# A change to a kernel

A Trainium2 kernel in Tile. Each change is traced through the code before it is run; then its result is given, and at the end why.

## The inputs

From the reference program:

~~~python
kernel_name = 'mk_recurrent_d1_jaxref_r4_19e06c'
def setup_inputs(seed: int=0):
    np.random.seed(seed)
    _w = jnp.asarray
    def _L0_attn_setup():
        import jax, jax.numpy as jnp
        import numpy as np
        EMBED_DIM = 256
        NUM_HEADS = 16
        CONTEXT = 250
        MAX_PERIOD = 10000.0
        HEAD_DIM = EMBED_DIM // NUM_HEADS
        def _apply_rope(q, k):
            B, H, T, D = q.shape
            ds = jnp.arange(D // 2, dtype=jnp.float32)
            freqs = jnp.exp(ds * (-np.log(MAX_PERIOD) * 2.0 / D))
            ts = jnp.arange(T, dtype=jnp.float32)
            ang = ts[:, None] * freqs[None, :]
            cos = jnp.cos(ang)
            sin = jnp.sin(ang)
            def rot(x):
                xr = x.reshape(B, H, T, D // 2, 2)
                xa, xb = (xr[..., 0], xr[..., 1])
                ya = xa * cos - xb * sin
                yb = xa * sin + xb * cos
                return jnp.stack([ya, yb], axis=-1).reshape(B, H, T, D)
            return (rot(q), rot(k))
        key = jax.random.key(seed)
        k1, k2, k3 = jax.random.split(key, 3)
        B, T = (2, 512)
        query = jax.random.normal(k1, (B, T, EMBED_DIM), jnp.float32)
        in_proj_w = jax.random.normal(k2, (3 * EMBED_DIM, EMBED_DIM), jnp.float32) * EMBED_DIM ** (-0.5)
        out_proj_w = jax.random.normal(k3, (EMBED_DIM, EMBED_DIM), jnp.float32) * EMBED_DIM ** (-0.5)
        return {'query': query, 'in_proj_w': in_proj_w, 'out_proj_w': out_proj_w}
    _L0_attn_in = _L0_attn_setup()
    def _L0_ffn_setup():
        import jax, jax.numpy as jnp
        import numpy as np
        import math
        D_IN = 256
        FEATURES = (1024, 1024, 256)
        BATCH, SEQ = (8, 512)
        def _conn_dense(kernel_bool, x):
            w = jnp.where(kernel_bool, jnp.float32(1.0), jnp.float32(-1.0))
            return x @ w
        key = jax.random.key(seed)
        kx, kk0, kk1, kk2 = jax.random.split(key, 4)
        x = jax.random.normal(kx, (BATCH, SEQ, D_IN), dtype=jnp.float32)
        k0 = jax.random.randint(kk0, (2 * D_IN, FEATURES[0]), 0, 2).astype(jnp.bool_)
        k1 = jax.random.randint(kk1, (FEATURES[0], FEATURES[1]), 0, 2).astype(jnp.bool_)
        k2 = jax.random.randint(kk2, (FEATURES[1], FEATURES[2]), 0, 2).astype(jnp.bool_)
        s0 = jnp.asarray(1.0 / math.sqrt(2 * D_IN), dtype=jnp.float32)
        s1 = jnp.asarray(1.0 / math.sqrt(FEATURES[0]), dtype=jnp.float32)
        s2 = jnp.asarray(1.0 / math.sqrt(FEATURES[1]), dtype=jnp.float32)
        return {'x': x, 'k0': k0, 'k1': k1, 'k2': k2, 's0': s0, 's1': s1, 's2': s2}
    _L0_ffn_in = _L0_ffn_setup()
    _d = {'L0_attn_query': _L0_attn_in['query'], 'L0_attn_in_proj_w': _L0_attn_in['in_proj_w'], 'L0_attn_out_proj_w': _L0_attn_in['out_proj_w'], 'L0_ffn_k0': _L0_ffn_in['k0'], 'L0_ffn_k1': _L0_ffn_in['k1'], 'L0_ffn_k2': _L0_ffn_in['k2'], 'L0_ffn_s0': _L0_ffn_in['s0'], 'L0_ffn_s1': _L0_ffn_in['s1'], 'L0_ffn_s2': _L0_ffn_in['s2']}
    _x0 = _d['L0_attn_query']
    _d['L0_attn_query'] = jax.random.normal(jax.random.fold_in(jax.random.key(seed), 1), (8, 512, 256), dtype=_x0.dtype)
    del _x0
    return _d
~~~

## The kernel

This version passes the check below.

~~~python
import heapq
import itertools
from contextlib import ExitStack
import concourse.bass as bass
import concourse.tile as tile
from concourse import mybir
from concourse.bass import ds, ts
from concourse.masks import make_identity
from concourse._compat import with_exitstack
F32 = mybir.dt.float32
F32R = mybir.dt.float32r
F16 = mybir.dt.float16
U8 = mybir.dt.uint8
AF = mybir.ActivationFunctionType
ALU = mybir.AluOpType
HEADS = 16
CONTEXT = 250
MAX_PERIOD = 10000.0
EPS = 1e-5
MASKED = -1e30
LEAST, MOST = 1e-20, 1e30
LEAST_VAR = 1e-11
X_SCALE, W1_SCALE = 2.0 ** 7, 2.0 ** -10
@with_exitstack
def tile_attention_times_gated_ffn(
    ctx: ExitStack,
    tc: tile.TileContext,
    x: bass.AP,
    x_t: bass.AP,
    w_qkv: bass.AP,
    w_o: bass.AP,
    k0: bass.AP,
    k1: bass.AP,
    k2: bass.AP,
    s: bass.AP,
    rope: bass.AP,
    out_t: bass.AP,
):
    nc = tc.nc
    P = 128
    B, T, E = x.shape
    H = HEADS
    D = E // H
    NT = T // P
    EC = E // P
    F0, F1 = k0.shape[1], k1.shape[1]
    NF0, NF1 = F0 // P, F1 // P
    SEEN = (CONTEXT + P) // 2 * 2
    WIN = 3 * P
    NG = H // 4
    assert CONTEXT <= 2 * P and D == 16 and EC == 2 and NT == 4 and NG == 4
    const = ctx.enter_context(tc.tile_pool(name="const", bufs=1))
    xpool = ctx.enter_context(tc.tile_pool(name="xpool", bufs=1))
    one = ctx.enter_context(tc.tile_pool(name="one", bufs=1))
    stacks = ctx.enter_context(tc.tile_pool(name="stacks", bufs=2))
    turned = ctx.enter_context(tc.tile_pool(name="turned", bufs=1))
    work = ctx.enter_context(tc.tile_pool(name="work", bufs=2))
    small = ctx.enter_context(tc.tile_pool(name="small", bufs=4))
    hpool = ctx.enter_context(tc.tile_pool(name="hpool", bufs=1))
    probs = ctx.enter_context(tc.tile_pool(name="probs", bufs=2))
    dram = ctx.enter_context(tc.tile_pool(name="dram", bufs=2, space=bass.MemoryType.DRAM))
    PSUM = bass.MemoryType.PSUM
    ps_s = ctx.enter_context(tc.tile_pool(name="ps_s", bufs=2, space=PSUM))
    ps_o = ctx.enter_context(tc.tile_pool(name="ps_o", bufs=1, space=PSUM))
    ps_m = ctx.enter_context(tc.tile_pool(name="ps_m", bufs=3, space=PSUM))
    xs = {}
    def load_x(b, t):
        xs[b, t] = xpool.tile([P, E], F32, tag=f"x{t}", name=f"x_{b}_{t}")
        queue = nc.scalar if b == 0 and t >= NT // 2 else nc.sync
        queue.dma_start(xs[b, t], x[b, ts(t, P), :])
    raw = ctx.enter_context(ExitStack())
    raw_pool = raw.enter_context(tc.tile_pool(name="raw", bufs=1))
    s_sb = const.tile([P, 5], F32, name="s_sb")
    first_half, second_half = s_sb[:, 3:4], s_sb[:, 4:5]
    wqkv_sb = const.tile([P, EC, 3 * E], F32, name="wqkv_sb")
    wo_sb = const.tile([P, EC, E], F32, name="wo_sb")
    rope_sb = const.tile([P, 2, T], F32, name="rope_sb")
    kb0 = raw_pool.tile([P, 2 * EC, F0], U8, name="kb0")
    kb1 = raw_pool.tile([P, NF0, F1], U8, name="kb1")
    kb2 = raw_pool.tile([P, NF1, E], U8, name="kb2")
    for t in range(NT):
        load_x(0, t)
    nc.scalar.dma_start(s_sb, s)
    for n in (1, 0, 2):
        nc.scalar.dma_start(
            wqkv_sb[:, :, ts(n, E)], w_qkv[:, ts(n, E)].rearrange("(c p) f -> p c f", p=P)
        )
    nc.sync.dma_start(kb0, k0.rearrange("(c p) f -> p c f", p=P))
    nc.sync.dma_start(rope_sb, rope.rearrange("i p t -> p i t"))
    nc.scalar.dma_start(kb1, k1.rearrange("(c p) f -> p c f", p=P))
    nc.sync.dma_start(kb2, k2.rearrange("(c p) f -> p c f", p=P))
    nc.sync.dma_start(wo_sb, w_o.rearrange("(c p) f -> p c f", p=P))
    ident = const.tile([P, P], F32, name="ident")
    make_identity(nc, ident)
    ones = const.tile([P, NT], F32, name="ones")
    nc.gpsimd.memset(ones, 1.0)
    minus_half = const.tile([P, NT], F32, name="minus_half")
    nc.gpsimd.memset(minus_half, -0.5)
    v_pad = const.tile([P, NT, H // 2, 3, D], F32, name="v_pad")
    nc.gpsimd.memset(v_pad, 1.0)
    counts = const.tile([P, 3 * B], F32, name="counts")
    moments = const.tile([P, 2, 32], F32, name="moments")
    nc.gpsimd.memset(moments, 0.0)
    w0, w1, w2 = (
        {
            p: const.tile(shape, dt, name=f"w{i}{p}_sb")
            for p, dt in (("h", F16), ("l", F32R))
        }
        for i, shape in enumerate(([P, EC, F0], [P, NF0, F1], [P, NF1, E]))
    )
    sgn = const.tile([P, 3], F32, name="sgn")
    sgnx = const.tile([P, 1], F32, name="sgnx")
    sgn2 = const.tile([P, 3], F32, name="sgn2")
    sgnn = const.tile([P, 3], F32, name="sgnn")
    scales = const.tile([P, 2], F32, name="scales")
    def signs():
        nc.vector.tensor_scalar(sgn2, s_sb[:, 0:3], 0.0, None, ALU.is_gt)
        nc.vector.tensor_scalar(sgnn, s_sb[:, 0:3], 0.0, None, ALU.is_lt)
        nc.vector.tensor_tensor(sgn, sgn2, sgnn, ALU.subtract)
        nc.vector.tensor_scalar(sgnx, sgn[:, 0:1], X_SCALE, None, ALU.mult)
        nc.vector.tensor_scalar(sgn2, sgn, 2.0 * W1_SCALE, None, ALU.mult)
        nc.vector.tensor_scalar(sgnn, sgn, -W1_SCALE, None, ALU.mult)
    def make_w0h(c):
        nc.vector.tensor_tensor(w0["h"][:, c], kb0[:, c], kb0[:, EC + c], ALU.subtract)
    def make_w0l(c):
        nc.scalar.copy(w0["l"][:, c], w0["h"][:, c])
    def make_w1(f, p, engine):
        w, k = w1[p][:, :, ts(f, P)], kb1[:, :, ts(f, P)]
        if engine is nc.scalar:
            nc.scalar.activation(w, k, AF.Identity, bias=sgnn[:, 1:2], scale=sgn2[:, 1:2])
        else:
            engine.tensor_scalar(w, k, sgn2[:, 1:2], sgnn[:, 1:2], ALU.mult, ALU.add)
    def make_w2():
        for p in "hl":
            nc.gpsimd.tensor_scalar(w2[p], kb2, 2.0, -1.0, ALU.mult, ALU.add)
        mag = small.tile([P, 3], F32, tag="mag", name="mag")
        nc.vector.tensor_tensor(mag, s_sb[:, 0:3], sgn, ALU.mult)
        nc.vector.tensor_scalar(
            mag[:, 0:1], mag[:, 0:1], 8.0 / (X_SCALE * W1_SCALE), mag[:, 1:2],
            ALU.mult, ALU.mult,
        )
        nc.vector.tensor_tensor(scales[:, 0:1], mag[:, 0:1], s_sb[:, 2:3], ALU.mult)
        nc.vector.tensor_scalar(scales[:, 1:2], scales[:, 0:1], -1.0, None, ALU.mult)
    SEQ = 42.0
    L1, L2, L3 = 0.87, 3.45, 1.87
    states = {}
    quick = set()
    def warm(count_):
        pw = ps_o.tile([P, P], F32, tag="po", name="warm")
        for n in range(count_):
            nc.tensor.matmul(pw, ident, ident, start=(n == 0), stop=(n == count_ - 1))
    def run(pieces):
        clock, count_, due = 0.0, itertools.count(), []
        def follow(at, more):
            for delay, f in more if isinstance(more, list) else ():
                heapq.heappush(due, (at + delay, next(count_), f))
        for _, cost, f in sorted(pieces, key=lambda piece: piece[0]):
            while due and due[0][0] <= clock:
                at, _, g = heapq.heappop(due)
                follow(at, g())
            more = f()
            clock += cost
            follow(clock, more)
        while due:
            at, _, g = heapq.heappop(due)
            follow(at, g())
    def stats(b):
        st = states[b] = {}
        n = 2 if b == 0 else NT
        mv = st["mv"] = moments[:, b % 2, : 3 * NT].rearrange("p (i t) -> p t i", t=NT)
        for t in range(NT):
            bn = small.tile([P, 6], F32, tag="bn", name=f"bn_{b}_{t}")
            nc.vector.bn_stats(bn, xs[b, t])
            nc.vector.bn_aggr(mv[:, t, 1:3], bn)
            if (t + 1) % n == 0:
                part = mv[:, t + 1 - n : t + 1, 0]
                nc.vector.tensor_scalar(part, mv[:, t + 1 - n : t + 1, 2], EPS, None, ALU.add)
                nc.gpsimd.tensor_tensor(part, part, minus_half[:, :n], ALU.pow)
        if b > 0:
            enough(b)
    def enough(b):
        mv = states[b]["mv"]
        nc.vector.scalar_tensor_tensor(
            mv[:, :, 2], mv[:, :, 2], LEAST_VAR, ones, ALU.is_ge, ALU.mult,
            accum_out=counts[:, 2 * B + b : 2 * B + b + 1],
        )
    raw_xT = {}
    def load_xT(b):
        raw_xT[b] = one.tile([P, EC, T], F32, tag="xT", name=f"xT_{b}")
        nc.sync.dma_start(raw_xT[b], x_t[b].rearrange("(c p) t -> p c t", p=P))
    def lay_down(b):
        turned_ = small.tile([P, 32], F32, tag="turned", name=f"moments_{b}")
        nc.vector.transpose(turned_, moments[:, b % 2])
        d = states[b]["moments"] = dram.tile([2 * NT, P], F32, tag="moments", name=f"d_{b}")
        for q in range(P // 32):
            nc.sync.dma_start(d[:, ts(q, 32)], turned_[32 * q : 32 * q + 2 * NT, :])
    def lay_over(b):
        st = states[b]
        of_all = st["of_all"] = turned.tile(
            [P, 2, T], F32, tag="mb", name=f"of_all_{b}", bufs=1
        )
        d = st["moments"].rearrange("(i t) p -> i (t p)", i=2)
        nc.sync.dma_start(of_all, d.partition_broadcast(P))
    def norm_turned(b, c):
        st = states[b]
        if c == 0:
            st["xT"] = raw_xT.pop(b)
            for p, dt in (("h", F16), ("l", F32R)):
                st["x" + p] = one.tile([P, EC, T], dt, tag="x" + p, name=f"x{p}_{b}")
        xT = st["xT"][:, c]
        for i, op in ((1, ALU.subtract), (0, ALU.mult)):
            nc.vector.tensor_tensor(xT, xT, st["of_all"][:, i], op)
        hi, lo = (st["x" + p][:, c] for p in "hl")
        def low():
            nc.vector.scalar_tensor_tensor(lo, xT, sgnx, hi, ALU.mult, ALU.subtract)
        return [(0.8, lambda: nc.scalar.mul(hi, xT, sgnx)), (1.3, low)]
    def norm(b, t):
        mv, xn = states[b]["mv"], xs[b, t]
        nc.vector.tensor_scalar(
            xn, xn, mv[:, t, 1:2], mv[:, t, 0:1], ALU.subtract, ALU.mult
        )
    def turn_x(b, t, plain=False):
        st = states[b]
        xn = xs.pop((b, t))
        if t == 0:
            st["xT"] = one.tile([P, EC, T], F32, tag="xT", name=f"xT_{b}")
            if plain:
                st["xp"] = one.tile([P, EC, T], F32, tag="xl", name=f"xp_{b}")
            else:
                for p, dt in (("h", F16), ("l", F32R)):
                    st["x" + p] = one.tile([P, EC, T], dt, tag="x" + p, name=f"x{p}_{b}")
        if not plain and t < 2:
            pt = ps_s.tile([P, 2, T], F32, tag="sc", name=f"xnT_ps_{b}_{t}")
            pt = pt[:, 0, : EC * P].rearrange("p (c q) -> p c q", c=EC)
        else:
            pt = ps_m.tile([P, EC, P], F32, tag="mm", name=f"xnT_ps_{b}_{t}")
        for c in range(EC):
            nc.tensor.transpose(pt[:, c, :], xn[:, ts(c, P)], ident)
        if plain:
            nc.vector.tensor_copy(st["xT"][:, :, ts(t, P)], pt)
            nc.scalar.mul(st["xp"][:, :, ts(t, P)], pt, sgnx)
            return
        hi, lo = (st["x" + p][:, :, ts(t, P)] for p in "hl")
        nc.scalar.copy(st["xT"][:, :, ts(t, P)], pt)
        st["parts", t] = [
            lambda: nc.scalar.mul(hi, pt, sgnx),
            lambda: nc.vector.scalar_tensor_tensor(lo, pt, sgnx, hi, ALU.mult, ALU.subtract),
        ]
        if t + 1 == NT:
            first_parts(2, 3)
    def first_parts(*tiles):
        for t in tiles:
            for f in states[0].pop(("parts", t)):
                f()
    def project_v(b, t):
        st = states[b]
        v = ps_m.tile([P, H // 2, 2, D], F32, tag="mm", name=f"v_ps_{b}_{t}")
        for c in range(EC):
            nc.tensor.matmul(
                v.rearrange("p n s d -> p (n s d)"),
                st["xT"][:, c, ts(t, P)],
                wqkv_sb[:, c, 2 * E :],
                start=(c == 0),
                stop=(c == EC - 1),
            )
        return [(0.0, lambda: nc.scalar.copy(v_pad[:, t, :, 0:3:2, :], v))]
    def project(b, what, part):
        st = states[b]
        col = E * "qk".index(what) + P * "ab".index(part)
        if b == 0 and what == "q":
            ps = ps_s.tile([P, 2, T], F32, tag="sc", name=f"{what}{part}_ps_{b}")[:, 0]
        else:
            ps = ps_m.tile([P, T], F32, tag="mm", name=f"{what}{part}_ps_{b}")
        for c in range(EC):
            nc.tensor.matmul(
                ps, wqkv_sb[:, c, ds(col, P)], st["xT"][:, c, :],
                start=(c == 0), stop=(c == EC - 1),
            )
        m = turned.tile(
            [P, 2, T], F32, tag=f"m{part}", name=f"m_{what}{part}_{b}",
            bufs=2 if part == "a" else 1,
        )
        st[what, part] = m
        hi_after, lo_after = (4.0, 5.1) if b else (7, 8.2) if what == "k" else (6, 7.2)
        def times(i):
            nc.vector.tensor_tensor(
                m[:, i], ps, rope_sb[:, i if part == "a" else 1 - i], ALU.mult
            )
        def both():
            times(0)
            times(1)
            if part == "b":
                return [
                    (1.4, lambda: rotate(b, what)),
                    (hi_after, lambda: split_hi(b, what)),
                    (lo_after, lambda: split_lo(b, what)),
                ]
        return [(1.5 if b == 0 and what + part == "qb" else 0.0, both)]
    def rotate(b, what):
        st = states[b]
        m, n = st[what, "a"], st.pop((what, "b"))
        for i, op in enumerate((ALU.subtract, ALU.add)):
            nc.gpsimd.tensor_tensor(m[:, i], m[:, i], n[:, i], op)
    def to_dram(b, what, part, tile_):
        st = states[b]
        for turn in range(2 if what == "q" else 1):
            if part == 0:
                st["dram", what, turn] = dram.tile(
                    [P, 4, T], F32, tag=f"{what}{turn}", name=f"d{what}{turn}_{b}"
                )
            nc.sync.dma_start(
                st["dram", what, turn][:, ds(2 * (part ^ turn), 2), :], tile_.bitcast(F32)
            )
    def split_hi(b, what):
        st = states[b]
        hi = st["hi"] = turned.tile([P, 2, T], F32R, tag="hi", name=f"{what}h_{b}")
        nc.scalar.copy(hi, st[what, "a"])
        to_dram(b, what, 0, hi)
    def split_lo(b, what):
        st = states[b]
        m = st.pop((what, "a"))
        lo = m.bitcast(F32R)
        nc.vector.tensor_tensor(lo, m, st["hi"].bitcast(F32), ALU.subtract)
        to_dram(b, what, 1, lo)
    def stack(b, g):
        st = states[b]
        for what in ("k0", "q0", "q1"):
            t = stacks.tile([P, T], F32R, tag=what, name=f"{what}_{b}_{g}")
            rows = st["dram", what[0], int(what[1])][32 * g : 32 * g + 32]
            nc.sync.dma_start(t.bitcast(F32), rows.rearrange("p n t -> (p n) t"))
            st[what, g] = t
    def prepare(b, plain=False):
        if b == 0 or plain:
            at = dict(stats=-40, norm=-38, x=-36, k=0, q=3, v=9.2)
            dp, dv = 1.5, 1.5
        else:
            at = dict(load=6, stats=9, down=10.5, over=12, norm=16.8, k=21.8, q=24.8, v=SEQ + 0.6)
            if b == 1:
                at.update(load=14.8, stats=12, down=17, over=18.8, norm=23, k=27, q=29)
            dp, dv = 1.5, 1.0
            at = {n: SEQ * (b - 1) + f for n, f in at.items()}
        out = [(at["stats"], 0, lambda: stats(b))]
        if "over" in at:
            out += [
                (at["load"], 0, lambda: load_xT(b)), (at["down"], 0, lambda: lay_down(b)),
                (at["over"], 0, lambda: lay_over(b)),
                (at["norm"], 0, lambda: norm_turned(b, 0)),
                (at["norm"] + 1.2, 0, lambda: norm_turned(b, 1)),
            ]
        for t in range(NT):
            if "over" not in at:
                out += [
                    (at["norm"] + t, 0, lambda t=t: norm(b, t)),
                    (at["x"] + t, 0.25, lambda t=t: turn_x(b, t, plain)),
                ]
            out.append((at["v"] + dv * t, 0.87, lambda t=t: project_v(b, t)))
        for what in "kq":
            out += [
                (at[what], 1.75, lambda w=what: project(b, w, "a")),
                (at[what] + dp, 1.75, lambda w=what: project(b, w, "b")),
            ]
        return out
    def layer(b, name, src, w, f, part=0, parts_=1, cols=slice(0, T)):
        st = states[b]
        nc_in = w["l"].shape[1]
        if f == 0 and part == 0 and cols.start == 0:
            for p, dt in (("h", F16), ("l", F32R)):
                st[name + p] = hpool.tile(
                    [P, NF0, T], dt, tag=f"{name}{p}", name=f"{name}{p}_{b}"
                )
        if part == 0:
            st["h"] = ps_m.tile([P, T], F32, tag="mm", name=f"h_ps_{b}_{f}")
        ph = st["h"][:, cols]
        of_both = [(p, c) for p in "hl" for c in range(nc_in)]
        n = len(of_both)
        for k in range(n * part // parts_, n * (part + 1) // parts_):
            p, c = of_both[k]
            nc.tensor.matmul(
                ph, w[p][:, c, ts(f, P)], st[src + p][:, c, cols],
                start=(k == 0), stop=(k == n - 1),
            )
        if part + 1 < parts_:
            return
        hi, lo = (st[name + p][:, f, cols] for p in "hl")
        def low():
            nc.vector.scalar_tensor_tensor(lo, ph, 0.0, hi, ALU.max, ALU.subtract)
        high = lambda: nc.scalar.activation(hi, ph, AF.Relu)
        return [(0.0, high), (0.6 if f + 1 < NF0 else 0.0, low)]
    def outputs(b):
        n = 1 if b + 1 < B else 2
        return [(f, ts(half, T // n)) for half in range(n) for f in range(EC)]
    def beside(b, u, tag):
        st = states[b]
        if b + 1 == B and u % 2:
            return st[tag][:, T // 2 :]
        if b + 1 == B and u == 2 and tag == "xr":
            st[tag] = turned.tile([P, 2, T], F32, tag="mb", name=f"xr_{b}_{u}", bufs=1)[:, 0]
        else:
            st[tag] = work.tile([P, T], F32, tag=tag, name=f"{tag}_{b}_{u}", bufs=1)
        return st[tag][:, : T // 2] if b + 1 == B else st[tag]
    def residual(b, u):
        f, cols = outputs(b)[u]
        xr = states[b]["xr", u] = beside(b, u, "xr")
        nc.sync.dma_start(xr, x_t[b, ts(f, P), cols])
    def last(b, u, how):
        st = states[b]
        f, cols = outputs(b)[u]
        if how == "final":
            pz = ps_s.tile([P, 2, T], F32, tag="sc", name=f"z_ps_{b}_{u}")[:, 0, : T // 2]
        else:
            pz = ps_m.tile([P, T], F32, tag="mm", name=f"z_ps_{b}_{u}")
            if b + 1 == B:
                pz = pz[:, : T // 2]
        if how == "at once":
            for c in range(NF1):
                nc.tensor.matmul(
                    pz, w2["l"][:, c, ts(f, P)].bitcast(F32), st["h2p"][:, c, cols],
                    start=(c == 0), stop=(c == NF1 - 1),
                )
        else:
            for p in "hl":
                for c in range(NF1):
                    nc.tensor.matmul(
                        pz, w2[p][:, c, ts(f, P)], st["h2" + p][:, c, cols],
                        start=(c == 0 and p == "h"), stop=(c == NF1 - 1 and p == "l"),
                    )
        if cols.start == 0:
            st["gate of", f] = outs.tile([P, T], F32, tag=f"gate{f}", name=f"gate_{b}_{f}")
        gate = st["gate", u] = st["gate of", f][:, cols]
        if how == "final":
            residual(b, u)
            den = beside(b, u, "den")
            def ends():
                nc.scalar.activation(den, pz, AF.Exp, scale=scales[:, 1:2])
                nc.scalar.activation(den, den, AF.Identity, bias=1.0)
                return [(0.0 if u == 2 else 0.88, ready)]
            def ready():
                nc.vector.reciprocal(den, den)
                nc.vector.scalar_tensor_tensor(
                    gate, pz, scales[:, 0:1], den, ALU.mult, ALU.mult
                )
            return [(0.0, ends)]
        def scale():
            nc.vector.tensor_scalar(gate, pz, scales[:, 0:1], None, ALU.mult)
            if how != "later":
                return [(7.5 if u == 0 else 11.0, lambda: gate_ready(b, u))]
        return [(0.0, scale)]
    def plain_ffn(b):
        st = states[b]
        for name, src, w in (("h1p", "xp", w0["l"]), ("h2p", "h1p", w1["l"])):
            h = st[name] = hpool.tile(
                [P, NF0, T], F32, tag=name[:2] + "l", name=f"{name}_{b}"
            )
            n = w.shape[1]
            for f in range(NF0):
                ps = ps_m.tile([P, T], F32, tag="mm", name=f"f_h_{b}_{f}")
                for c in range(n):
                    nc.tensor.matmul(
                        ps, w[:, c, ts(f, P)].bitcast(F32), st[src][:, c, :],
                        start=(c == 0), stop=(c == n - 1),
                    )
                nc.scalar.activation(h[:, f], ps, AF.Relu)
    def gate_ready(b, u):
        st = states[b]
        residual(b, u)
        gate, den = st["gate", u], beside(b, u, "den")
        nc.scalar.activation(den, gate, AF.Exp, scale=-1.0)
        width = T // 2 if b + 1 == B else T
        def add():
            nc.gpsimd.tensor_scalar(den, den, 1.0, None, ALU.add)
            return [(0.9 + 1.1 * k, lambda k=k: invert_(k)) for k in range(2)]
        def invert_(k):
            part = den[:, ts(k, width // 2)]
            nc.vector.reciprocal(part, part)
            if k == 1:
                return [(1.8, lambda: nc.gpsimd.tensor_tensor(gate, gate, den, ALU.mult))]
        return [(0.5, add)]
    HALF = NF1 * L2 / 2 + 2 * L3
    def last_at(b, u):
        if b + 1 < B:
            return SEQ * (b + 1) + 4 * L1 * (u + 1) + 2 * L3 * u
        return SEQ * b + NF0 * L1 + NT * L3 + HALF * (u // 2 + 1) - 2 * L3 + L3 * (u % 2)
    def late(b, u):
        if b + 1 == B:
            return last_at(b, 3) + L3 + 0.9 * u
        return SEQ * (b + 1) + (33.5 + 6.4 * u if b + 2 < B else 19.2 + 5.0 * u)
    def finish_ffn(b, u, how):
        quick.add(last_at(b, u))
        out = [(last_at(b, u), L3 * (2 if b + 1 < B else 1), lambda: last(b, u, how))]
        if how == "later":
            out.append((late(b, u) - 4.5, 0, lambda: gate_ready(b, u)))
        return out
    def ffn(b):
        now = SEQ * b + (NT * L3 if b == 0 else 0)
        out = []
        for f in range(NF0):
            quick.add(now)
            out.append((now, L1, lambda f=f: layer(b, "h1", "x", w0, f)))
            now += L1
            if f % 4 == 3 and b > 0:
                now += 2 * L3
        if b + 1 == B:
            for half in range(2):
                cols = ts(half, T // 2)
                for f in range(NF1):
                    quick.add(now)
                    out.append((
                        now, L2 / 2,
                        lambda f=f, cols=cols: layer(b, "h2", "h1", w1, f, cols=cols),
                    ))
                    now += L2 / 2
                now += 2 * L3
            return out
        for f in range(NF1):
            quick.add(now)
            for i in range(2):
                out.append(
                    (now, L2 / 2, lambda f=f, i=i: layer(b, "h2", "h1", w1, f, i, 2))
                )
                now += L2 / 2
        return out
    seen = [min(SEEN, T - j * P) for j in range(NT)]
    assert seen == [378, 378, 256, 128]
    cut = T - seen[0]
    whole_0, whole_1, whole_2, whole_3 = ((j, 0, n) for j, n in enumerate(seen))
    left_1, right_1 = (1, 0, cut), (1, cut, seen[1] - cut)
    steps = [
        [(0, *whole_0), (0, *left_1)],
        [(0, *right_1), (0, *whole_2)],
        [(0, *whole_3), (1, *whole_0)],
        [(1, *whole_1), (1, *whole_3)],
        [(1, *whole_2), (2, *whole_2)],
        [(2, *whole_0), (2, *left_1)],
        [(2, *right_1), (2, *whole_3), (3, *whole_3)],
        [(3, *whole_0), (3, *left_1)],
        [(3, *right_1), (3, *whole_2)],
    ]
    used = [[n for n, step_ in enumerate(steps) if g in {x[0] for x in step_}] for g in range(NG)]
    pending = []
    def once(f):
        calls = [f]
        return lambda: calls.pop()() if calls else None
    def scores(b, i):
        st = states[b]
        sc = [
            ps_s.tile([P, 2, T], F32, tag="sc", name=f"sc_{b}_{i}_{half}")
            for half in range(2)
        ]
        off = 0
        for g, j, first, n in steps[i]:
            for turn in range(2):
                for r in range(4):
                    row = slice(32 * r, 32 * r + 32)
                    nc.tensor.matmul(
                        sc[r // 2][:, r % 2, ds(off, n)],
                        st["k0", g][row, ts(j, P)],
                        st[f"q{turn}", g][row, ds(j * P + first, n)],
                        start=(turn == 0),
                        stop=(turn == 1),
                        skip_group_check=True,
                    )
            off += n
        return sc, off
    def exponentials(b, i, sc, n):
        p = probs.tile([P, 4, T], F32, tag="p", name=f"p_{b}_{i}")
        def exps():
            half_of(0)
            return [(0.3, second)]
        def half_of(half):
            nc.scalar.activation(
                p[:, 2 * half : 2 * half + 2, :n], sc[half][:, :, :n], AF.Exp,
                scale=D ** -0.5,
            )
        second = once(lambda: half_of(1) or [(0.6, masks)])
        masks = once(lambda: mask(i, p))
        return p, lambda: (second(), masks()), once(exps)
    def mask(i, p):
        off = 0
        for g, j, first, n in steps[i]:
            if first == 0:
                block = p[:, :, ds(off, P)]
                nc.gpsimd.affine_select(
                    out=block, in_=block, compare_op=ALU.is_ge, fill=0.0,
                    base=0, pattern=[[0, 4], [1, P]], channel_multiplier=-1,
                )
            beyond = first + n - CONTEXT
            if beyond > 0:
                block = p[:, :, ds(off + n - beyond, beyond)]
                nc.gpsimd.affine_select(
                    out=block, in_=block, compare_op=ALU.is_ge,
                    fill=0.0, base=-1, pattern=[[0, 4], [-1, beyond]],
                    channel_multiplier=1,
                )
            off += n
    def v_columns(j, g, r):
        of_pair = v_pad[:, j, 4 * (g // 2) + r].rearrange("p three d -> p (three d)")
        return of_pair[:, ds(D * (g % 2), 2 * D)]
    over = []
    def values(b, i, p):
        st = states[b]
        blocks, off = [], 0
        for g, j, first, n in steps[i]:
            blocks.append((g, j, first, n, p, off))
            off += n
        g = over[0][0] if over else blocks[0][0]
        assert over or i == 0 or st["group"] == g or blocks[0][1:3] == (0, 0)
        now = [x for x in over + blocks if x[0] == g]
        now.sort(key=lambda x: x[1:3] != (0, 0))
        over[:] = [x for x in blocks if x[0] != g]
        if now[0][1:3] == (0, 0):
            st["po"] = ps_o.tile([P, T], F32, tag="po", name=f"po_{b}_{g}")
            st["group"] = g
        po = st["po"]
        done = i >= used[g][-1]
        for k, (_, j, first, n, p_, off) in enumerate(now):
            for r in range(4):
                nc.tensor.matmul(
                    po[32 * r : 32 * r + 32, ds(j * P + first, n)],
                    v_columns(j, g, r),
                    p_[:, r, ds(off, n)],
                    start=(j == 0),
                    stop=(done and k == len(now) - 1),
                    skip_group_check=True,
                )
        if done:
            return [(0.0, lambda: keep(b, g, po))]
    def keep(b, g, po):
        st = states[b]
        if g % 2 == 0:
            for name, rows in (("V", first_half), ("S", second_half)):
                tile_ = st["half", name] = outs.tile(
                    [P, T], F32, tag=f"{name}{g // 2}", name=f"{name}_{b}_{g}",
                    bufs=2 if name == "V" else 1,
                )
                nc.scalar.mul(tile_, po, rows)
        else:
            for name, rows in (("V", second_half), ("S", first_half)):
                tile_ = st[name, g // 2] = st.pop(("half", name))
                nc.vector.scalar_tensor_tensor(tile_, po, rows, tile_, ALU.mult, ALU.add)
    def flush():
        if pending:
            *before, of_step = pending.pop()
            for f in before:
                f()
            return values(*of_step)
    def step(b, i):
        sc, n = scores(b, i)
        had = len(pending)
        more = flush() or []
        p, masks, exps = exponentials(b, i, sc, n)
        pending.append((exps, masks, (b, i, p)))
        return [(-0.7 if had else 0.0, exps)] + more
    def attention(b, among):
        first, end = SEQ * b + (20.6 if b == 0 else 0.0), ends_at(b)
        inside = sorted((at, cost) for at, cost, _ in among if first <= at < end)
        whole = sum(cost for _, cost in inside)
        times, done = [], 0.0
        places = {}
        for at, cost in inside:
            if at in quick or b == 0:
                places[at] = done
            done += cost
        for n in range(len(steps)):
            at = min(places, key=lambda at: abs(places[at] * len(steps) - whole * n))
            del places[at]
            times.append(at - 0.01)
        out = []
        for n in range(len(steps)):
            out.append((times[n], 1.7, lambda n=n: step(b, n)))
        for g in range(NG):
            at = times[used[g - 2][-1]] + 0.01 if g > 1 else first - (
                2.0 if b == 0 else 4.0 if b == 1 else 9.0
            )
            if b and g == 1:
                at = first + 0.01
            out.append((at, 0, lambda g=g: stack(b, g)))
        if b + 1 == B:
            out.append((end, 0.7, flush))
        return out
    def ends_at(b):
        return SEQ * b + (30.0 if b + 1 == B else SEQ)
    def invert(b, pair, n):
        part = states[b]["S", pair][:, ts(n, T // 4)]
        nc.vector.reciprocal(part, part)
    def divide(b, pair):
        st = states[b]
        V, S = st["V", pair], st["S", pair]
        R = turned.tile([P, 2, T], F32, tag="hi", name=f"R_{b}_{pair}")[:, 0]
        nc.vector.stream_shuffle(R, S, [(n + D) % 32 for n in range(32)])
        def product():
            nc.gpsimd.tensor_tensor(V, V, R, ALU.mult)
            return [(3.0 if b + 1 < B else 0.0, below)]
        def below():
            nc.gpsimd.tensor_scalar(R, S, 1 / MOST, None, ALU.is_ge)
            return [(4.0 if b + 1 < B else 1.5, count)]
        def count():
            n = 2 * b + pair
            nc.vector.scalar_tensor_tensor(
                R, S, 1 / LEAST, R, ALU.is_le, ALU.mult, accum_out=counts[:, n : n + 1]
            )
        return [(2.0, product)]
    def project_o(b, u, final=False):
        st = states[b]
        f, cols = outputs(b)[u]
        xr = st["xr", u]
        pp = ps_m.tile([P, T], F32, tag="mm", name=f"att_ps_{b}_{u}")
        if b + 1 == B:
            pp = pp[:, : T // 2]
        for c in range(EC):
            nc.tensor.matmul(
                pp, wo_sb[:, c, ts(f, P)], st["V", c][:, cols],
                start=(c == 0), stop=(c == EC - 1),
            )
        if final and u in (1, 2):
            if u == 1:
                st["att"] = turned.tile([P, 2, T], F32, tag="ma", name=f"att_{b}", bufs=2)
            att = st["att"][:, u - 1, : T // 2]
            def out_of_psum():
                y = st["gate", u]
                nc.scalar.copy(att, pp)
                nc.gpsimd.tensor_tensor(y, y, att, ALU.mult)
                adder = nc.vector if u == 1 else nc.gpsimd
                adder.tensor_tensor(y, y, xr, ALU.add)
                nc.sync.dma_start(out_t[b, ts(f, P), cols], y)
            return [(0.0, out_of_psum)]
        def product():
            y = st["gate", u]
            nc.vector.tensor_tensor(y, pp, y, ALU.mult)
            return [(0.0 if final else 0.5, store)]
        def store():
            y = st.pop(("gate", u))
            very_last = final and u + 1 == len(outputs(b))
            adder, queue = (nc.vector, nc.scalar) if very_last else (nc.gpsimd, nc.sync)
            adder.tensor_tensor(y, y, xr, ALU.add)
            queue.dma_start(out_t[b, ts(f, P), cols], y)
        return [(0.0, product)]
    def finish(b, final=False):
        out = []
        for u in range(len(outputs(b))):
            out.append((
                late(b, u), 1.75 if b + 1 < B else 0.87,
                lambda u=u: project_o(b, u, final),
            ))
        return out
    def divisions(b):
        out = []
        for pair in range(2):
            if b + 1 < B:
                first, d = (SEQ * b + 30.0, 2.0) if pair == 0 else (SEQ * (b + 1) + 4.2, 2.0)
            else:
                first, d = SEQ * b + (20.0 if pair == 0 else 30.6), 1.3
            for n in range(4):
                out.append((first + d * n, 0, lambda p=pair, n=n: invert(b, p, n)))
            out.append((first + d * 4, 0, lambda p=pair: divide(b, p)))
        return out
    whole = small.tile([1, 1], mybir.dt.int32, tag="whole", name="whole")
    def add_up():
        total = ps_m.tile([1, 3 * B], F32, tag="mm", name="total")
        nc.tensor.matmul(total, ones[:, 0:1], counts, start=True, stop=True)
        found_f = small.tile([1, 1], F32, tag="found", name="found_f")
        nc.vector.tensor_reduce(found_f, total, mybir.AxisListType.X, ALU.add)
        nc.vector.tensor_copy(whole, found_f)
    outs = None
    def swap():
        nonlocal outs
        raw.close()
        outs = ctx.enter_context(tc.tile_pool(name="outs", bufs=1))
    everything = [
        (-34.6, 0, signs), (-40.5, 0, lambda: warm(9)), (-34.7, 0, lambda: warm(2)),
        (-32.5, 0, lambda: warm(1)), (-31.0, 0, lambda: enough(0)),
        (-32.7, 0, lambda: first_parts(0, 1)),
        (19.2, 0, make_w2), (22.5, 0, swap), (SEQ * (B - 1) + 45.0, 0, add_up),
    ]
    for c in range(EC):
        everything += [
            (-34.4 if c == 0 else -32.8, 0, lambda c=c: make_w0h(c)),
            (-32.9 if c == 0 else -32.6, 0, lambda c=c: make_w0l(c)),
        ]
    for w, f, at, engine in (
        ("l", 0, -20, nc.gpsimd), ("l", 1, -19, nc.gpsimd), ("l", 2, 5.1, nc.gpsimd),
        ("h", 0, -17, nc.scalar), ("h", 1, -16, nc.scalar), ("h", 2, 5.2, nc.gpsimd),
        ("l", 3, 11.8, nc.gpsimd), ("l", 4, 11.9, nc.gpsimd), ("l", 5, 12.0, nc.gpsimd),
        ("l", 6, 19.3, nc.gpsimd), ("l", 7, 19.4, nc.gpsimd), ("h", 3, 15.2, nc.scalar),
        ("h", 4, 17.0, nc.scalar), ("h", 5, 18.7, nc.scalar), ("h", 6, 20.4, nc.scalar),
        ("h", 7, 22.2, nc.scalar),
    ):
        everything.append((at, 0, lambda f=f, w=w, e=engine: make_w1(f, w, e)))
    for b in range(B):
        everything += prepare(b) + ffn(b)
        for u in range(len(outputs(b))):
            how = "later" if b + 1 < B else "soon" if u < 2 else "final"
            everything += finish_ffn(b, u, how)
        for t in range(NT):
            if b + 1 < B:
                at = SEQ * b + 1.5 if b else 2.0
                everything.append((at + t, 0, lambda b=b, t=t: load_x(b + 1, t)))
        everything += divisions(b) + finish(b, b + 1 == B)
    for b in range(B):
        everything += attention(b, everything)
    ET = mybir.EngineType
    with tc.manual_schedule(engines={ET.PE, ET.DVE, ET.Activation, ET.Pool, ET.SP}):
        run(everything)
    n_rows = P * 2 * B * T + B * T
    found = nc.values_load(whole[0:1, 0:1], min_val=0, max_val=n_rows)
    def shifted(b, g, t, r, po):
        st = states[b]
        row = slice(32 * r, 32 * r + 32)
        j0 = max(0, t - 2)
        n = (t + 1 - j0) * P
        h = 4 * g + r
        sc = ps_s.tile([P, 2, T], F32, tag="sc", name=f"f_sc_{b}_{t}_{h}")
        for turn in range(2):
            nc.tensor.matmul(
                sc[:, 0, :n],
                st[f"q{turn}", g][row, ts(t, P)],
                st["k0", g][row, ds(j0 * P, n)],
                start=(turn == 0),
                stop=(turn == 1),
            )
        p = probs.tile([P, 4, WIN], F32, tag="p", name=f"f_p_{b}_{t}_{h}")
        x_, e, eT = p[:, 0, :n], p[:, 1, :n], p[:, 2, :]
        nc.scalar.copy(x_, sc[:, 0, :n])
        off = (t - j0) * P
        nc.gpsimd.affine_select(
            out=x_, in_=x_, compare_op=ALU.is_ge, fill=MASKED,
            base=off, pattern=[[-1, n]], channel_multiplier=1,
        )
        nc.gpsimd.affine_select(
            out=x_, in_=x_, compare_op=ALU.is_ge, fill=MASKED,
            base=CONTEXT - 1 - off, pattern=[[1, n]], channel_multiplier=-1,
        )
        top = small.tile([P, 1], F32, tag="top", name=f"f_top_{b}_{t}_{h}")
        nc.vector.tensor_reduce(top, x_, mybir.AxisListType.X, ALU.max)
        nc.vector.tensor_scalar(x_, x_, top, None, ALU.subtract)
        nc.scalar.activation(e, x_, AF.Exp, scale=D ** -0.5)
        pt = ps_s.tile([P, 2, T], F32, tag="sc", name=f"f_pt_{b}_{t}_{h}")
        for j in range(n // P):
            nc.tensor.transpose(pt[:, 0, ts(j, P)], e[:, ts(j, P)], ident)
        nc.scalar.copy(eT[:, :n], pt[:, 0, :n])
        for j in range(n // P):
            nc.tensor.matmul(
                po[32 * r : 32 * r + 32, ts(t, P)],
                v_columns(j0 + j, g, r),
                eT[:, ts(j, P)],
                start=(j == 0),
                stop=(j == n // P - 1),
            )
    with tc.If(found < n_rows):
        for b in range(B):
            for t in range(NT):
                load_x(b, t)
            run(prepare(b, plain=True))
            plain_ffn(b)
            for u in range(len(outputs(b))):
                run(finish_ffn(b, u, "at once"))
            for g in range(NG):
                stack(b, g)
                po = ps_o.tile([P, T], F32, tag="po", name=f"f_po_{b}_{g}")
                for t in range(NT):
                    for r in range(4):
                        shifted(b, g, t, r, po)
                keep(b, g, po)
            run(divisions(b))
            run(finish(b))
def _rope(t, d):
    import numpy as np
    i = np.arange(d // 2, dtype=np.float32)
    freqs = np.exp(i * np.float32(-np.log(MAX_PERIOD) * 2.0 / d)).astype(np.float32)
    ang = np.arange(t, dtype=np.float32)[:, None] * freqs[None, :]
    both = np.stack([np.cos(ang).T, np.sin(ang).T])
    return np.tile(both, (1, HEADS, 1)).astype(np.float32)
def kernel(**inputs):
    import numpy as np
    import concourse.bacc as bacc
    from concourse.bass_utils import run_bass_kernel_spmd
    given = {k: np.asarray(v) for k, v in inputs.items()}
    x = given["L0_attn_query"]
    B, T, E = x.shape
    D = E // HEADS
    pairs = np.arange(E).reshape(HEADS, D // 2, 2).transpose(2, 0, 1).reshape(-1)
    by_place = np.arange(E).reshape(2, 2, 4, D).transpose(0, 2, 1, 3).reshape(-1)
    order = np.concatenate([pairs, E + pairs, 2 * E + by_place])
    scales = [given[f"L0_ffn_s{i}"].reshape(()) for i in range(3)]
    s = np.tile(np.array(scales + [0, 0], np.float32), (128, 1))
    s[:, 3] = np.arange(128) % 32 < D
    s[:, 4] = 1 - s[:, 3]
    laid_out = {
        "x": x,
        "x_t": x.transpose(0, 2, 1),
        "w_qkv": given["L0_attn_in_proj_w"][order].T,
        "w_o": given["L0_attn_out_proj_w"].T[by_place],
        "k0": given["L0_ffn_k0"],
        "k1": given["L0_ffn_k1"],
        "k2": given["L0_ffn_k2"],
        "s": s,
        "rope": _rope(T, D),
    }
    nc = bacc.Bacc(
        "TRN2", target_bir_lowering=False, num_devices=1, dynamic_dma_scratch_size=1024
    )
    arrays, args = {}, []
    for name, a in laid_out.items():
        a = np.ascontiguousarray(a)
        arrays[f"in_{name}_dram"] = a
        args.append(
            nc.dram_tensor(
                f"in_{name}_dram", a.shape, mybir.dt.from_np(a.dtype), kind="ExternalInput"
            ).ap()
        )
    args.append(nc.dram_tensor("out_dram", (B, E, T), F32, kind="ExternalOutput").ap())
    with tile.TileContext(nc) as tc:
        tile_attention_times_gated_ffn(tc, *args)
    r = run_bass_kernel_spmd(nc, [arrays], core_ids=[0])
    return np.ascontiguousarray(r.results[0]["out_dram"].transpose(0, 2, 1))
~~~

## The check

Each version is built for the chip and then run in the instruction-level simulator with its race detector on. The run must end, and the outputs must be finite and agree with the reference within bounds. A version can fail by a data race, a semaphore race, a deadlock, NaN or inf, wrong values, a read of memory that it has not written, or a refusal by the build. The simulator fills memory that was never written with NaN and refuses most reads of bytes that still belong to an earlier tile. Tile gives a tile its slot at its first write; tiles of one tag take their slots in the order in which the code first writes them, while other ready work may be reordered; a deadlock over slots is found when the kernel is built.

## Change 1, to the kernel above

~~~diff
--- before.py
+++ after.py
@@ -229,7 +229,10 @@
             else:
                 for p, dt in (("h", F16), ("l", F32R)):
                     st["x" + p] = one.tile([P, EC, T], dt, tag="x" + p, name=f"x{p}_{b}")
-        if not plain and t < 2:
+        if not plain and t == 2:
+            pt = ps_o.tile([P, T], F32, tag="po", name=f"xnT_ps_{b}_{t}")
+            pt = pt[:, : EC * P].rearrange("p (c q) -> p c q", c=EC)
+        elif not plain and t < 2:
             pt = ps_s.tile([P, 2, T], F32, tag="sc", name=f"xnT_ps_{b}_{t}")
             pt = pt[:, 0, : EC * P].rearrange("p (c q) -> p c q", c=EC)
         else:
@@ -247,14 +250,18 @@
             lambda: nc.vector.scalar_tensor_tensor(lo, pt, sgnx, hi, ALU.mult, ALU.subtract),
         ]
         if t + 1 == NT:
-            first_parts(2, 3)
+            first_parts(0, 1)
     def first_parts(*tiles):
         for t in tiles:
             for f in states[0].pop(("parts", t)):
                 f()
     def project_v(b, t):
         st = states[b]
-        v = ps_m.tile([P, H // 2, 2, D], F32, tag="mm", name=f"v_ps_{b}_{t}")
+        if b == 0:
+            v = ps_s.tile([P, 2, T], F32, tag="sc", name=f"v_ps_{b}_{t}")[:, 0, :E]
+            v = v.rearrange("p (n s d) -> p n s d", s=2, d=D)
+        else:
+            v = ps_m.tile([P, H // 2, 2, D], F32, tag="mm", name=f"v_ps_{b}_{t}")
         for c in range(EC):
             nc.tensor.matmul(
                 v.rearrange("p n s d -> p (n s d)"),
@@ -264,24 +271,30 @@
                 stop=(c == EC - 1),
             )
         return [(0.0, lambda: nc.scalar.copy(v_pad[:, t, :, 0:3:2, :], v))]
-    def project(b, what, part):
+    def project(b, what, part, half=None):
         st = states[b]
         col = E * "qk".index(what) + P * "ab".index(part)
         if b == 0 and what == "q":
             ps = ps_s.tile([P, 2, T], F32, tag="sc", name=f"{what}{part}_ps_{b}")[:, 0]
+        elif half == 1:
+            ps = st.pop(part)
         else:
             ps = ps_m.tile([P, T], F32, tag="mm", name=f"{what}{part}_ps_{b}")
-        for c in range(EC):
-            nc.tensor.matmul(
-                ps, wqkv_sb[:, c, ds(col, P)], st["xT"][:, c, :],
-                start=(c == 0), stop=(c == EC - 1),
-            )
+            st[part] = ps
+        for cols in [slice(0, T)] if half is None else [ts(half, T // 2)]:
+            for c in range(EC):
+                nc.tensor.matmul(
+                    ps[:, cols], wqkv_sb[:, c, ds(col, P)], st["xT"][:, c, cols],
+                    start=(c == 0), stop=(c == EC - 1),
+                )
+        if half == 0:
+            return
         m = turned.tile(
             [P, 2, T], F32, tag=f"m{part}", name=f"m_{what}{part}_{b}",
             bufs=2 if part == "a" else 1,
         )
         st[what, part] = m
-        hi_after, lo_after = (4.0, 5.1) if b else (7, 8.2) if what == "k" else (6, 7.2)
+        hi_after, lo_after = (4.0, 5.1) if b else (4.5, 5.7) if what == "k" else (5, 6.2)
         def times(i):
             nc.vector.tensor_tensor(
                 m[:, i], ps, rope_sb[:, i if part == "a" else 1 - i], ALU.mult
@@ -334,9 +347,9 @@
             at = dict(stats=-40, norm=-38, x=-36, k=0, q=3, v=9.2)
             dp, dv = 1.5, 1.5
         else:
-            at = dict(load=6, stats=9, down=10.5, over=12, norm=16.8, k=21.8, q=24.8, v=SEQ + 0.6)
+            at = dict(load=10, stats=9, down=10.5, over=12, norm=16.8, k=21.8, q=24.8, v=SEQ + 5.2)
             if b == 1:
-                at.update(load=14.8, stats=12, down=17, over=18.8, norm=23, k=27, q=29)
+                at.update(load=18.65, stats=15, down=18, over=18.7, norm=24.8, k=26.6, q=28.4)
             dp, dv = 1.5, 1.0
             at = {n: SEQ * (b - 1) + f for n, f in at.items()}
         out = [(at["stats"], 0, lambda: stats(b))]
@@ -355,10 +368,16 @@
                 ]
             out.append((at["v"] + dv * t, 0.87, lambda t=t: project_v(b, t)))
         for what in "kq":
-            out += [
-                (at[what], 1.75, lambda w=what: project(b, w, "a")),
-                (at[what] + dp, 1.75, lambda w=what: project(b, w, "b")),
-            ]
+            for n, part in enumerate("ab"):
+                if b == 0 and what == "k" and not plain:
+                    out += [
+                        (-34.3 if n == 0 else -32.95, 0.87, lambda p=part: project(b, "k", p, 0)),
+                        (at["k"] + dp * n, 0.87, lambda p=part: project(b, "k", p, 1)),
+                    ]
+                else:
+                    out.append((
+                        at[what] + dp * n, 1.75, lambda w=what, p=part: project(b, w, p),
+                    ))
         return out
     def layer(b, name, src, w, f, part=0, parts_=1, cols=slice(0, T)):
         st = states[b]
@@ -483,7 +502,7 @@
     def late(b, u):
         if b + 1 == B:
             return last_at(b, 3) + L3 + 0.9 * u
-        return SEQ * (b + 1) + (33.5 + 6.4 * u if b + 2 < B else 19.2 + 5.0 * u)
+        return SEQ * (b + 1) + (33.5 + 6.4 * u if b + 2 < B else 20.5 + 5.0 * u)
     def finish_ffn(b, u, how):
         quick.add(last_at(b, u))
         out = [(last_at(b, u), L3 * (2 if b + 1 < B else 1), lambda: last(b, u, how))]
@@ -637,16 +656,18 @@
             for name, rows in (("V", second_half), ("S", first_half)):
                 tile_ = st[name, g // 2] = st.pop(("half", name))
                 nc.vector.scalar_tensor_tensor(tile_, po, rows, tile_, ALU.mult, ALU.add)
-    def flush():
-        if pending:
-            *before, of_step = pending.pop()
+    def flush(leave=0):
+        out = []
+        while len(pending) > leave:
+            *before, of_step = pending.pop(0)
             for f in before:
                 f()
-            return values(*of_step)
+            out += values(*of_step) or []
+        return out
     def step(b, i):
         sc, n = scores(b, i)
         had = len(pending)
-        more = flush() or []
+        more = flush(leave=1 if i < 2 else 0)
         p, masks, exps = exponentials(b, i, sc, n)
         pending.append((exps, masks, (b, i, p)))
         return [(-0.7 if had else 0.0, exps)] + more
@@ -669,7 +690,7 @@
             out.append((times[n], 1.7, lambda n=n: step(b, n)))
         for g in range(NG):
             at = times[used[g - 2][-1]] + 0.01 if g > 1 else first - (
-                2.0 if b == 0 else 4.0 if b == 1 else 9.0
+                3.5 if b == 0 else 4.0 if b == 1 else 9.0
             )
             if b and g == 1:
                 at = first + 0.01
@@ -678,7 +699,7 @@
             out.append((end, 0.7, flush))
         return out
     def ends_at(b):
-        return SEQ * b + (30.0 if b + 1 == B else SEQ)
+        return SEQ * b + (36.0 if b + 1 == B else SEQ)
     def invert(b, pair, n):
         part = states[b]["S", pair][:, ts(n, T // 4)]
         nc.vector.reciprocal(part, part)
@@ -746,9 +767,9 @@
         out = []
         for pair in range(2):
             if b + 1 < B:
-                first, d = (SEQ * b + 30.0, 2.0) if pair == 0 else (SEQ * (b + 1) + 4.2, 2.0)
+                first, d = (SEQ * b + 30.0, 2.0) if pair == 0 else (SEQ * (b + 1) + 6.5, 2.0)
             else:
-                first, d = SEQ * b + (20.0 if pair == 0 else 30.6), 1.3
+                first, d = SEQ * b + (24 if pair == 0 else 36.6), 1.3
             for n in range(4):
                 out.append((first + d * n, 0, lambda p=pair, n=n: invert(b, p, n)))
             out.append((first + d * 4, 0, lambda p=pair: divide(b, p)))
@@ -766,9 +787,9 @@
         raw.close()
         outs = ctx.enter_context(tc.tile_pool(name="outs", bufs=1))
     everything = [
-        (-34.6, 0, signs), (-40.5, 0, lambda: warm(9)), (-34.7, 0, lambda: warm(2)),
-        (-32.5, 0, lambda: warm(1)), (-31.0, 0, lambda: enough(0)),
-        (-32.7, 0, lambda: first_parts(0, 1)),
+        (-34.6, 0, signs), (-40.5, 0, lambda: warm(9)), (-34.7, 0, lambda: warm(0)),
+        (-31.0, 0, lambda: enough(0)),
+        (-32.7, 0, lambda: first_parts(2, 3)),
         (19.2, 0, make_w2), (22.5, 0, swap), (SEQ * (B - 1) + 45.0, 0, add_up),
     ]
     for c in range(EC):
~~~

### Trace

1. The hunks in order.
 - `turn_x`: tile 2 of batch 0 moves from `ps_m` to `ps_o` (tag `po`, 1 slot).
 - `first_parts(0, 1)` now runs inside `turn_x` for t=3, and `(2, 3)` at key -32.7.
 - `project_v` of batch 0 moves to `ps_s`.
 - `project` gets a `half`, and K of batch 0 is made in two column halves of one `ps_m` bank.
 - `hi_after`/`lo_after` shrink for batch 0.
 - `prepare` times move (`load`, `v=SEQ + 5.2`, the b=1 set), with the K half pieces at -34.3 and -32.95.
 - `late` for b=6 becomes 20.5.
 - `flush(leave)` lets `pending` hold two steps.
 - Stacks 0 and 1 of batch 0 run at `first - 3.5`.
 - `ends_at` of the last batch goes from 30 to 36.
 - `divisions`: pair 1 starts at +6.5; the last batch starts at 24 and 36.6.
 - `everything`: `warm(0)` replaces `warm(2)`, and `warm(1)` is gone.

2. PSUM slots in the prologue, in key order.
 - -36 and -35: tiles 0 and 1 take the two `sc` slots.
 - -34.3: K a takes `mm` slot 1 and reads `xT` columns 0:256, which the copies of tiles 0 and 1 wrote.
 - -34: tile 2 takes `po` after `warm(9)`.
 - -33: tile 3 takes `mm` slot 2, and parts 0 and 1 run. `sgnx` exists from `signs` at -34.6.
 - -32.95: K b takes `mm` slot 3.
 - -32.7: parts 2 and 3 free slot 2 and `po`.
 The next `mm` user is the K second half at 0, through `st.pop(part)`, and then `layer` at 7.48. No slot cycle. `warm(0)` makes a tile that nothing writes, so it takes no slot.

3. Does the second half's `start=(c == 0)` destroy the first half? The Trainium skill (PSUM) says that `first_mm` clears bits over the bank and not data. The first group had its `stop` and gets no further matmul, so columns 0:256 survive until `times` reads them.

4. Operands of `project_v` for b=0: `[:, 0, :E]` is 256 contiguous fp32 in one bank, split 8x2x16, read by ScalarE. At 9.2 the `sc` slots belong to q a (already read) and q b. The q b `both` is due at clock 9.48, and the clock is 9.72 by then. Legal.

5. `hi` (1 slot) in batch 0: K b's `both` runs at clock 4.48, so K hi is at 8.98 and K lo at 10.18. Q b's `both` is at 9.48, so Q hi is at 14.48 and Q lo at 15.68. K lo precedes Q hi. `stack` at key 17.1 runs with the clock near 21.9, so the DRAM tiles are complete.

6. `flush(leave=1 if i < 2 else 0)`:
 - Step (b,0): pending [(b-1,8)], none popped, then two held.
 - Step (b,1): pops (b-1,8), appends (b,1).
 - Step (b,2): pops (b,0) and (b,1), and only then makes a new `p`.
 The `probs` pool has 2 slots, enough. For b=0 nothing is popped before step 2.

7. Is `v_pad` overwritten too early or read too early? For 1≤b≤6 the costs in the window add to 56.02, a ninth being 6.22. The nearest `quick` places give step 0 at -0.01, step 1 at 3.47 and step 2 at 8.95. V copies run at 5.2 to 8.2, after values (b-1,8) and before values (b,0). For b=7 the costs below 36 add to 44.13, a ninth being 4.90: step 1 at 3.47, step 2 at 7.21. That step reads j=0,1,2; V of tile 2 is at 7.2 with its copy due at once. j=3 (8.2) is needed only at step 3 (10.69). Closed, narrowly.

8. Does `invert` find `S`? Pair 1 of b-1 at +6.5 follows `keep(b-1,3)` after step 1 at 3.47. For b=0 pair 0, step 5 lands at 29.955 and `keep(0,1)` runs before the invert at 30.0. For b=7, step 5 at 19.605 is before 24, and the flush at 36 is before 36.6. For b≥2, `load` at 10 follows the last V at 8.2, so slot `xT` is free. In b=1, `of_all` is last read at 26.0, before K b wants tag `mb` at 28.1.

9. Who writes all of `counts` before `add_up`? `counts = const.tile([P, 3 * B], ...)` gets no memset. Columns 0..15 come only from `count()` with `accum_out=counts[:, n : n + 1]`, and columns 16..23 from `enough`. The reader is `nc.tensor.matmul(total, ones[:, 0:1], counts, ...)` at key 294 + 45.0.
 For b=7, pair 1, `divide` is at `first + d * 4` = 36.6 + 5.2 = 41.8. Call the clock there c. The chain is `(2.0, product)`, then 0.0 to `below`, then 1.5 to `count`, so `count` is due at c + 3.5.

10. How far does the clock go between keys 41.8 and 45.0? The last batch's second half of `h2` starts at 14.44 + 13.8 + 3.74 = 31.98 with pieces 1.725 apart: ..., 40.605, 42.33, 44.055. Only the last two lie between, giving 3.45. The other costed pieces lie outside: `last(7,2)` is at 45.78, `project_o(7,...)` from 49.52, the flush at 36, and every step below 36. So when `run` reaches `add_up`, `while due and due[0][0] <= clock` compares c + 3.5 with c + 3.45 and leaves `count` in the heap.

11. Was that so before? `divide` was at 30.6 + 5.2 = 35.8, with five h2 pieces (37.155 to 44.055) before 45.0, or 8.625 of clock, so `count` came first. The change breaks it by 0.05.

12. Consequence: `add_up` is emitted ahead of the instruction that writes column 15 (2·7 + 1). Under `manual_schedule`, code order is what fixes the dependency: the matmul reads `counts[:, 15]` with no writer before it, and the later `count` becomes a write after that read. The column lives in the one-slot `const` pool and has never been written. The NaN fill then flows through `total` into `found_f` and `whole`, which `values_load` takes. This holds on every timing, since the order is made in Python.

13. Remaining places: the 5 or so moved times of b=6 (`gate_ready` at 16 and 21, `project_o` at 20.5 and 25.5) follow the product of pair 1, whose divide is at 14.5. The fallback uses `half=None`. Likely nothing there comes too early.

14. Weighing: slots, V ordering and the split K group all close. The certain fault is the read of the unwritten column 15 of `counts` by `add_up`. Its first sign should be a read of never-written memory; the same read could also be reported as NaN on the way.

Verdict before the run: it reads memory that it has not written, or goes out of bounds (chance of passing: 6 in 100).

### Result

The version read memory that it had not written, or went out of bounds.

~~~text
RuntimeError: Attempt to read data for sbuf tensor counts_131 (id: 21) accessed memory that's partially uninitialized
~~~

## Trying a fix

Steps 9 to 12 already found it: `counts_131` in the message is `counts`, and its uninitialized part is column 15, read by `add_up` at clock c + 3.45 while `count` is due at c + 3.5. The repair must emit `add_up` after that last `count`.

~~~diff
--- before.py
+++ after.py
@@ -791,5 +791,5 @@
         (-31.0, 0, lambda: enough(0)),
         (-32.7, 0, lambda: first_parts(2, 3)),
-        (19.2, 0, make_w2), (22.5, 0, swap), (SEQ * (B - 1) + 45.0, 0, add_up),
+        (19.2, 0, make_w2), (22.5, 0, swap), (SEQ * (B - 1) + 46.0, 0, add_up),
     ]
     for c in range(EC):
~~~

At key 46.0 `add_up` follows `last(7, 2)` at 45.78, whose cost 1.87 raises the clock to c + 5.32, so `count` at c + 3.5 is emitted first. `last(7, 2)` uses `ps_s`, so the `mm` order around `total` stays as it was. What remains is a fault hidden behind the stopped run, in the final outputs or a race. The recounted batch 7 order of `keep`, `invert`, `product` and `project_o` holds, so a pass is likely. Chance of passing: 88 in 100.

The patched version passed the check.

The run confirms that with `add_up` at key 46.0 the read of `counts` no longer fails, and that no other fault showed in the simulator; nothing was run on a chip. It cures the fault: `count` falls due 1.82 of clock before the clock value at which `add_up` goes out, `add_up` moves from key 45.0 to 46.0, past the one piece `last(7, 2)`, and every line of the change stays. Shortening the 1.5 in `below` to 1.0 would also order them by the count (3.0 against 3.45); not run.

## Why change 1 failed

The rule is in `run`: a deferred call goes out before a piece only if `due[0][0] <= clock`, and the clock grows by the costs of pieces, not by the distance between keys. Its other half is the checker's ban on unwritten reads.

On a chip the matmul would sum leftover SBUF bytes, so the choice at `tc.If(found < n_rows)` would rest on garbage (not run).

The trace in hindsight. Steps 9 to 11 decided it, and they hold on a recount. The result settles step 14's open point: the unwritten read is reported, and no NaN is. Step 7's narrow `v_pad` ordering for batch 7 recounts too (step 2 at 7.21, V of tile 2 at 7.2), and the patched version, which leaves it alone, passed. The trace named no second fault and none showed. Step 12 goes too far in one point: the read itself was refused, so in the run no NaN flowed into `found_f` and `whole`. Step 13 is wrong for `gate_ready` at 16: no costed piece lies between keys 14.5 and 16, so the product of pair 1, due 2.0 of clock after its `divide`, is emitted later than that call. This does no harm, since `gate_ready` uses neither `V` nor `R`. Step 12's claim about code order under `manual_schedule` rests on builder behaviour not printed; the message and the pass agree with it.

To carry over. When pieces of a hand-timed schedule move, add up the delays of each deferred chain and compare them with the cost that the clock gains before the piece that reads the chain's last write. Sorted keys alone do not order deferred calls.
